# Moving the gate-times-value product of the scan input from the Vector engine to GpSimd, interleaved with GpSimd's power steps

A Trainium2 kernel in raw Bass, reviewed for correctness before it was run.

## The reference

~~~python
import numpy as np
import jax
import jax.numpy as jnp
def _softmax(x, axis=-1):
    return jax.nn.softmax(x, axis=axis)
def _gelu(x):
    return jax.nn.gelu(x, approximate=True)
def _silu(x):
    return jax.nn.silu(x)
def _sigmoid(x):
    return jax.nn.sigmoid(x)
def _layernorm(x, axis=-1, eps=1e-05):
    m = jnp.mean(x, axis=axis, keepdims=True)
    v = jnp.var(x, axis=axis, keepdims=True)
    return (x - m) / jnp.sqrt(v + eps)
def _scatter_add(tgt, idx, src, axis=0):
    return tgt.at[idx].add(src)
def _segment_sum(src, seg, n):
    return jax.ops.segment_sum(src, seg, n)
kernel_name = 'mk_sandwich_d1_jaxref_r4_552781'
def setup_inputs(seed: int=0):
    np.random.seed(seed)
    _w = jnp.asarray
    def _L0_attn_setup():
        import jax, jax.numpy as jnp
        import numpy as np
        B, S, D, M, TOPK = (4, 512, 256, 4, 2)
        def _linear_scan(x_scan, a):
            def combine(c1, c2):
                a1, x1 = c1
                a2, x2 = c2
                return (a1 * a2, a2 * x1 + x2)
            _, h = jax.lax.associative_scan(combine, (a, x_scan), axis=-2)
            return h
        key = jax.random.key(seed)
        ks = jax.random.split(key, 8)
        s = 1.0 / np.sqrt(D)
        return {'x': jax.random.normal(ks[0], (B, S, D), jnp.float32), 'Wg': jax.random.uniform(ks[1], (M, D, D), jnp.float32, -s, s), 'bg': jax.random.uniform(ks[2], (M, D), jnp.float32, -s, s), 'Wv': jax.random.uniform(ks[3], (M, D, D), jnp.float32, -s, s), 'bv': jax.random.uniform(ks[4], (M, D), jnp.float32, -s, s), 'Wd': jax.random.uniform(ks[5], (M, D, D), jnp.float32, -s, s), 'bd': jnp.ones((M, D), jnp.float32), 'gate_W': jax.random.uniform(ks[6], (D, M), jnp.float32, -s, s)}
    _L0_attn_in = _L0_attn_setup()
    def _L0_ffn_setup():
        import jax, jax.numpy as jnp
        import numpy as np
        B, S, D, H, E = (64, 256, 256, 64, 8)
        EPS = 1e-05
        key = jax.random.key(seed)
        ks = jax.random.split(key, 8)
        x = jax.random.normal(ks[0], (B, S, D), jnp.float32)
        return {'x': x, 'ln_g': jnp.ones((D,), jnp.float32), 'ln_b': jnp.zeros((D,), jnp.float32), 'bn_g': jnp.ones((D,), jnp.float32), 'bn_b': jnp.zeros((D,), jnp.float32), 'bn_mean': jax.random.normal(ks[1], (D,), jnp.float32) * 0.01, 'bn_var': jnp.ones((D,), jnp.float32), 'Wr': jax.random.normal(ks[2], (D, E), jnp.float32) * 0.02, 'br': jnp.zeros((E,), jnp.float32), 'W_down': jax.random.normal(ks[3], (E, D, H), jnp.float32) * 0.02, 'b_down': jnp.zeros((E, H), jnp.float32), 'W_up': jax.random.normal(ks[4], (E, H, D), jnp.float32) * 0.02, 'b_up': jnp.zeros((E, D), jnp.float32)}
    _L0_ffn_in = _L0_ffn_setup()
    _d = {'L0_attn_x': _L0_attn_in['x'], 'L0_attn_Wg': _L0_attn_in['Wg'], 'L0_attn_bg': _L0_attn_in['bg'], 'L0_attn_Wv': _L0_attn_in['Wv'], 'L0_attn_bv': _L0_attn_in['bv'], 'L0_attn_Wd': _L0_attn_in['Wd'], 'L0_attn_bd': _L0_attn_in['bd'], 'L0_attn_gate_W': _L0_attn_in['gate_W'], 'L0_ffn_ln_g': _L0_ffn_in['ln_g'], 'L0_ffn_ln_b': _L0_ffn_in['ln_b'], 'L0_ffn_bn_g': _L0_ffn_in['bn_g'], 'L0_ffn_bn_b': _L0_ffn_in['bn_b'], 'L0_ffn_bn_mean': _L0_ffn_in['bn_mean'], 'L0_ffn_bn_var': _L0_ffn_in['bn_var'], 'L0_ffn_Wr': _L0_ffn_in['Wr'], 'L0_ffn_br': _L0_ffn_in['br'], 'L0_ffn_W_down': _L0_ffn_in['W_down'], 'L0_ffn_b_down': _L0_ffn_in['b_down'], 'L0_ffn_W_up': _L0_ffn_in['W_up'], 'L0_ffn_b_up': _L0_ffn_in['b_up']}
    _x0 = _d['L0_attn_x']
    _d['L0_attn_x'] = jax.random.normal(jax.random.fold_in(jax.random.key(seed), 1), (8, 1024, 256), dtype=_x0.dtype)
    del _x0
    return _d
def reference(L0_attn_x, L0_attn_Wg, L0_attn_bg, L0_attn_Wv, L0_attn_bv, L0_attn_Wd, L0_attn_bd, L0_attn_gate_W, L0_ffn_ln_g, L0_ffn_ln_b, L0_ffn_bn_g, L0_ffn_bn_b, L0_ffn_bn_mean, L0_ffn_bn_var, L0_ffn_Wr, L0_ffn_br, L0_ffn_W_down, L0_ffn_b_down, L0_ffn_W_up, L0_ffn_b_up):
    def _L0_attn_ref(x, Wg, bg, Wv, bv, Wd, bd, gate_W):
        import jax, jax.numpy as jnp
        import numpy as np
        B, S, D, M, TOPK = (4, 512, 256, 4, 2)
        def _linear_scan(x_scan, a):
            def combine(c1, c2):
                a1, x1 = c1
                a2, x2 = c2
                return (a1 * a2, a2 * x1 + x2)
            _, h = jax.lax.associative_scan(combine, (a, x_scan), axis=-2)
            return h
        gate_logits = jnp.einsum('bsd,dm->bsm', x, gate_W)
        top_vals, top_idx = jax.lax.top_k(gate_logits, TOPK)
        weights = jax.nn.softmax(top_vals, axis=-1)
        g = jnp.einsum('bsd,mde->mbse', x, Wg) + bg[:, None, None, :]
        v = jnp.einsum('bsd,mde->mbse', x, Wv) + bv[:, None, None, :]
        d = jnp.einsum('bsd,mde->mbse', x, Wd) + bd[:, None, None, :]
        x_scan = jax.nn.sigmoid(g) * jnp.tanh(v)
        a = 0.001 + 0.998 * jax.nn.sigmoid(d)
        h = _linear_scan(x_scan, a)
        comb = jnp.sum(jax.nn.one_hot(top_idx, M, dtype=x.dtype) * weights[..., None], axis=-2)
        return jnp.einsum('bsm,mbsd->bsd', comb, h)
    def _L0_ffn_ref(x, ln_g, ln_b, bn_g, bn_b, bn_mean, bn_var, Wr, br, W_down, b_down, W_up, b_up):
        import jax, jax.numpy as jnp
        import numpy as np
        B, S, D, H, E = (64, 256, 256, 64, 8)
        EPS = 1e-05
        mu = jnp.mean(x, axis=-1, keepdims=True)
        var = jnp.var(x, axis=-1, keepdims=True)
        z = (x - mu) * jax.lax.rsqrt(var + EPS) * ln_g + ln_b
        z_sent = jnp.mean(z, axis=1)
        z_bn = (z_sent - bn_mean) * jax.lax.rsqrt(bn_var + EPS) * bn_g + bn_b
        probs = jax.nn.softmax(z_bn @ Wr + br, axis=-1)
        idx = jnp.argmax(probs, axis=-1)
        gate = jnp.take_along_axis(probs, idx[:, None], axis=1)[:, 0]
        h = jax.nn.relu(jnp.einsum('bsd,bdh->bsh', z, W_down[idx]) + b_down[idx][:, None, :])
        y = jnp.einsum('bsh,bhd->bsd', h, W_up[idx]) + b_up[idx][:, None, :]
        return y * gate[:, None, None]
    x = L0_attn_x
    x = x + _layernorm(_L0_attn_ref(_layernorm(x, axis=-1), L0_attn_Wg, L0_attn_bg, L0_attn_Wv, L0_attn_bv, L0_attn_Wd, L0_attn_bd, L0_attn_gate_W), axis=-1)
    x = x + _layernorm(_L0_ffn_ref(_layernorm(x, axis=-1), L0_ffn_ln_g, L0_ffn_ln_b, L0_ffn_bn_g, L0_ffn_bn_b, L0_ffn_bn_mean, L0_ffn_bn_var, L0_ffn_Wr, L0_ffn_br, L0_ffn_W_down, L0_ffn_b_down, L0_ffn_W_up, L0_ffn_b_up), axis=-1)
    return x
_drawn_inputs = setup_inputs
def setup_inputs(seed=0):
    import zlib
    import numpy as np
    out = dict(_drawn_inputs(seed))
    spreads = {'L0_attn_bd': (1.0, 0.2),
     'L0_ffn_ln_g': (1.0, 0.2),
     'L0_ffn_ln_b': (0.0, 0.532),
     'L0_ffn_bn_g': (1.0, 0.6),
     'L0_ffn_bn_b': (0.0, 2.0),
     'L0_ffn_bn_var': (1.0, 0.6),
     'L0_ffn_br': (0.0, 0.8),
     'L0_ffn_b_down': (0.0, 0.1),
     'L0_ffn_b_up': (0.0, 0.1)}
    factors = {'L0_attn_bg': 5.764, 'L0_ffn_bn_mean': 64.0, 'L0_ffn_Wr': 8.0}
    for name, (base, spread) in spreads.items():
        noise = np.random.default_rng([zlib.crc32(name.encode()), seed]).standard_normal(out[name].shape)
        drawn = base * np.exp(spread * noise) if base else spread * noise
        out[name] = jnp.asarray(drawn.astype(out[name].dtype))
    for name, factor in factors.items():
        out[name] = (out[name] * factor).astype(out[name].dtype)
    return out
~~~

## The kernel before

This version passed the check below.

Parts that the change does not touch are left out, as marked.

~~~python
from collections import namedtuple
from contextlib import ExitStack
import concourse.bass as bass
from concourse import mybir
ALU = mybir.AluOpType
ACT = mybir.ActivationFunctionType
AX = mybir.AxisListType
F32 = mybir.dt.float32
F16 = mybir.dt.float16
I32 = mybir.dt.int32
P = 128
EPS = 1e-5
X_SCALE = 2.0 ** 11
W_SCALE = 2.0 ** 8
H_SCALE = 2.0 ** 6
Q_W = 1 / (X_SCALE * W_SCALE)
GATE, DECAY, VALUE = range(3)
KINDS = (GATE, DECAY, VALUE)
BANKS = 3
CHUNK = 512
Batch = namedtuple("Batch", "n par cut")
Piece = namedtuple("Piece", "q plane c")
def mixer_kernel(nc, x, Wg, bg, Wv, bv, Wd, bd, gate_W, ln_g, ln_b, bn_g, bn_b, bn_mean, bn_var,
                 Wr, br, W_down, b_down, W_up, b_up, out):
    B, S, D = x.shape
    M = Wg.shape[0]
    E, _, H = W_down.shape
    KT = D // P
    T = S // P
    C = S // CHUNK
    PLANES = M * KT
    EVAC = PLANES * 3 * C
    assert KT == 2 and T == 8 and C == 2 and M == 4 and 2 * H == P and EVAC % BANKS == 0
    assert B % 2 == 0 and B >= 4
    BIAS = {GATE: 0, VALUE: PLANES, DECAY: 2 * PLANES}
    LN_G, LN_B, BN_G, BN_B, BN_MEAN, BN_VAR = (3 * PLANES + KT * j for j in range(6))
    B_DOWN = BN_VAR + KT
    VECS = B_DOWN + E
    UP1 = KT * 2 * H
    UP2 = UP1 + D
    HB = UP2 + D
    EXPERT = HB + 2
    x_t = x.rearrange("b (t p) d -> b p t d", p=P)
    out_t = out.rearrange("b (t p) d -> b p t d", p=P)
    comb_dram = nc.dram_tensor("comb_dram", [2, M * S], F32, kind="Internal").ap()
    with ExitStack() as ctx:
        def sb(name, shape, dt=F32):
            return ctx.enter_context(nc.sbuf_tensor(name, shape, dt))
        def sem(name):
            return ctx.enter_context(nc.semaphore(name))
# ... lines 51 to 75 left out
        uh, ul = u_split[:, 0], u_split[:, 1]
        gate_s = sb("gate_s", [P, 2, S])
        value_s = sb("value_s", [P, 2, S])
        decay_s = sb("decay_s", [P, 2, S])
        hid = sb("hid", [P, PLANES, S])
# ... lines 81 to 110 left out
        ps_main = ctx.enter_context(nc.psum_tensor("ps_main", [P, BANKS, CHUNK], F32))
        ps_aux = ctx.enter_context(nc.psum_tensor("ps_aux", [P, 4, CHUNK], F32))
        ps_misc = ctx.enter_context(nc.psum_tensor("ps_misc", [P, CHUNK], F32))
# ... lines 114 to 129 left out
        main_filled = sem("main_filled")
        main_read = sem("main_read")
        decay_ready = sem("decay_ready")
        input_ready = sem("input_ready")
        scanned = sem("scanned")
        carried = sem("carried")
# ... lines 136 to 145 left out
        comb_loaded = [sem(f"comb_loaded{m}") for m in range(M)]
        a_turned, a_link, a_root_in, a_root = sem("a_turned"), sem("a_link"), sem("a_root_in"), sem("a_root")
        resid_loaded, t_ready, t_link = sem("resid_loaded"), sem("t_ready"), sem("t_link")
        t_root_in, t_root, t_scaled, u_ready, u_turned = (
            sem("t_root_in"), sem("t_root"), sem("t_scaled"), sem("u_ready"), sem("u_turned"))
        u_first_ready = sem("u_first_ready")
        uh_ready, ul_ready = sem("uh_ready"), sem("ul_ready")
# ... lines 153 to 157 left out
        up_in_ready, up_done = sem("up_in_ready"), sem("up_done")
        y_link, y_root_in, y_root, out_link = sem("y_link"), sem("y_root_in"), sem("y_root"), sem("out_link")
        y_scaled = sem("y_scaled")
        y_normed = sem("y_normed")
        out_ready, out_stored = sem("out_ready"), sem("out_stored")
        MIX_LINKS, ROUTE_LINKS, STAT_LINKS, OUT_LINKS = 12, 14, 3, 1
# ... lines 164 to 173 left out
        def tile(t):
            return slice(t * P, (t + 1) * P)
        def chunks(c):
            return range(C) if c is None else (c,)
        def tokens(c):
# ... lines 179 to 185 left out
        def done(b, c=None):
            return C * b.n + (C if c is None else c + 1)
        def pieces(b):
            if b.cut:
                return [Piece(PLANES * c + p, p, c) for c in range(C) for p in range(PLANES)]
            return [Piece(p, p, None) for p in range(PLANES)]
        def banks(b):
            return [(pc, c, kind) for pc in pieces(b) for c in chunks(pc.c) for kind in KINDS]
        def banks_before(pc):
            return 3 * pc.q * (C if pc.c is None else 1)
        late_rows = x_in[:, 0]
        def staged(buf, pc, c):
            return buf[:, pc.q % 2, tokens(c) if pc.c is None else chunk(pc.q // 2 % 2)]
        def states(pc):
# ... lines 200 to 268 left out
            for a in range(2):
                sp.dma_start(up_stage[a * H:(a + 1) * H], W_up.rearrange("e h d -> h e d")
                             ).then_inc(experts_loaded, 16)
            for row in (64, 96):
                sp.dma_start(up_bias_stage[row:row + 1], b_up.rearrange("(a e) d -> a e d", a=1)
                             ).then_inc(experts_loaded, 16)
            for m in (2, 3):
                sp.wait_ge(w_hi_ready, 3 * (m - 1))
                sp.wait_ge(w_lo_ready, 3 * (m - 1))
                load_mixer(m)
            save_comb(first)
            for m in range(M):
                load_comb(first, m)
            sp.dma_start(resid[:, 0], x_t[0]).then_inc(resid_loaded, 16)
            def run(bt, nx, pv):
                if pv:
                    sp.wait_ge(experts_ready, 6)
                    load_resid(bt)
                    load_expert(pv)
                save_comb(nx)
                for m in range(M):
                    sp.wait_ge(weighed, PLANES * bt.n + KT * (m + 1))
                    load_comb(nx, m)
                if pv:
                    store(pv)
            def last(bt, pv):
                load_resid(bt)
                load_expert(pv)
                load_expert(bt)
                store(pv)
                for part in range(2 * C):
                    sp.wait_ge(out_ready, C * bt.n + part + 1)
                    s = slice(part * T // (2 * C), (part + 1) * T // (2 * C))
                    sp.dma_start(out_t[bt.n, :, s], t_rows(bt)[:, s]).then_inc(out_stored, 16)
                sp.wait_ge(out_stored, 16 * (B + 2 * C))
            iterations(sp, run, last)
        @block.gpsimd
        def _(pool):
            pool.memset(ident[:], 0.0).then_inc(ident_zero, 1)
            pool.wait_ge(ident_zero, 1)
            pool.affine_select(out=ident[:], in_=ident[:], compare_op=ALU.not_equal, fill=1.0, base=0,
                               pattern=[[-1, P]], channel_multiplier=1).then_inc(ident_ready, 1)
            pool.memset(neg_half[:], -0.5).then_inc(pool_consts, 1)
            pool.memset(ones[:], 1.0).then_inc(pool_consts, 1)
            for m in range(M):
                pool.memset(rank_init[:, :, m], float(M - 1 - m)).then_inc(pool_consts, 1)
            for e in range(E):
                pool.memset(order8[:, e:e + 1], float(E - e)).then_inc(pool_consts, 1)
            def power(key, ready, rooted, b, c=None):
                pool.wait_ge(ready, done(b, c))
                pool.tensor_tensor(root[key][:, span(c)], root_in[key][:, span(c)], neg_half[:, span(c)],
                                   ALU.pow).then_inc(rooted, units(c))
            pool.wait_ge(pool_consts, 2 + M + E)
            for c in range(C):
                power("x", x_root_in, x_root, Batch(0, 0, False), c)
            def bn_power():
                pool.wait_ge(bn_root_in, 1)
                pool.tensor_tensor(small[:, 1], small[:, 0], neg_half[:, 0:KT], ALU.pow).then_inc(bn_root, 1)
            def run(bt, nx, pv):
                if not pv:
                    bn_power()
                power("x", x_root_in, x_root, nx)
                if pv:
                    power("a", a_root_in, a_root, pv)
                if pv:
                    power("t", t_root_in, t_root, pv)
                if pv:
                    power("y", y_root_in, y_root, pv)
            def last(bt, pv):
                power("a", a_root_in, a_root, pv)
                power("t", t_root_in, t_root, pv)
                power("y", y_root_in, y_root, pv)
                for c in range(C):
                    power("a", a_root_in, a_root, bt, c)
                for c in range(C):
                    power("t", t_root_in, t_root, bt, c)
                for c in range(C):
                    power("y", y_root_in, y_root, bt, c)
            iterations(pool, run, last)
        @block.scalar
        def _(act):
            first = Batch(0, 0, False)
            def mixer_high(m):
                for kind in KINDS:
                    act.wait_ge(w_loaded[m][kind], 16)
                    act.activation(w_hi[:, 3 * m + kind], w_stage[:, m % 2, kind], ACT.Copy, scale=W_SCALE
                                   ).then_inc(w_hi_ready, 1)
            def high_x(nx, c=None):
                for cc in chunks(c):
                    for k in range(KT):
                        act.wait_ge(x_turned, KT * C * nx.n + KT * cc + k + 1)
                        act.activation(xh[:, nx.par, k, chunk(cc)], ps_aux[:, KT * cc + k], ACT.Copy
                                       ).then_inc(xh_ready, 1)
            def shares(nx):
                act.wait_ge(margin_ready, nx.n + 1)
                act.activation(share[:], margin[:], ACT.Sigmoid).then_inc(share_ready, 1)
            def evacuate(bt, i, bank, first):
                pc, c, kind = bank
                m, half = divmod(pc.plane, KT)
                col = BIAS[kind] + KT * m + half
                fresh = i - banks_before(pc) < 3
                behind = 3 if bt.cut and pc.q >= 2 else 1
                if fresh and not (first and pc.q < 2) and not (bt.cut and pc.q in (2, 3)):
                    if kind == GATE:
                        act.wait_ge(input_ready, PLANES * bt.n + pc.q - behind)
                    if kind == DECAY:
                        act.wait_ge(scanned, PLANES * bt.n + pc.q - behind)
                buf = {GATE: gate_s, DECAY: decay_s, VALUE: value_s}[kind]
                act.wait_ge(main_filled, EVAC * bt.n + i + 1)
                act.activation(staged(buf, pc, c), ps_main[:, i % BANKS],
                               ACT.Tanh if kind == VALUE else ACT.Sigmoid,
                               bias=vecs[:, col:col + 1], scale=Q_W).then_inc(main_read, 1)
                if kind == VALUE and c == chunks(pc.c)[-1]:
                    act.wait_ge(main_read, EVAC * bt.n + i)
                    d = staged(decay_s, pc, pc.c)
                    act.activation(d, d, ACT.Copy, bias=0.001, scale=0.998).then_inc(decay_ready, 1)
            def high_u(pv, c=None):
                for cc in chunks(c):
                    for k in range(KT):
                        act.wait_ge(u_turned, KT * C * pv.n + KT * cc + k + 1)
                        act.activation(uh[:, k, chunk(cc)], ps_aux[:, KT * cc + k], ACT.Copy,
                                       accum_out=u_sums[:, k, cc:cc + 1]).then_inc(uh_ready, 1)
            def router_sigmoids(pv):
                act.wait_ge(delta_ready, pv.n + 1)
                act.activation(r8[:, 1], r8[:, 0], ACT.Sigmoid)
                act.activation(r8[:, 2], r8[:, 0], ACT.Sigmoid, scale=-1.0).then_inc(sig_ready, 1)
            def hidden_part(pv, c):
                act.wait_ge(down_done, done(pv, c))
                act.activation(h32[H:P, chunk(c)], ps_aux[H:P, 2 + c], ACT.Identity,
                               bias=expert[H:P, HB:HB + 2].bitcast(F32), scale=Q_W * H_SCALE).then_inc(hp_ready, 1)
            def high_h(pv, c):
                act.wait_ge(h_ready, done(pv, c))
# ... lines 401 to 460 left out
            def last(bt, pv):
                for i, bank in enumerate(banks(bt)):
                    if i in (18, 19):
                        normalise_t(pv, tiles(i - 18))
                    if i >= EVAC - T + 1:
                        act.wait_ge(y_scaled, pv.n + 1)
                        scale_rows(pv, [i - (EVAC - T + 1)], late_rows)
                    if i in (23, 24):
                        high_u(pv, i - 23)
# ... lines 470 to 490 left out
        def _(dve):
# ... lines 492 to 526 left out
            def x_moments(nx, c=None):
                for cc in chunks(c):
                    dve.wait_ge(x_loaded[cc], 16 * nx.n + 16)
                moments_of("x", lambda t: x_in[:, nx.par, t], chunk_linker(x_link, STAT_LINKS, nx, c), x_root_in,
# ... lines 531 to 539 left out
            def scale_t(pv, c=None):
                shift_of("t", t_root, t_scaled, pv, c)
            def low_x(nx, c=None):
                for cc in chunks(c):
                    for k in range(KT):
                        dve.wait_ge(xh_ready, KT * C * nx.n + KT * cc + k + 1)
                        dve.tensor_tensor(xl[:, nx.par, k, chunk(cc)], ps_aux[:, KT * cc + k],
                                          xh[:, nx.par, k, chunk(cc)], ALU.subtract).then_inc(xl_ready, 1)
            def rank_mixers(nx):
                link = linker(mix_link, MIX_LINKS * nx.n)
                dve.wait_ge(gates_done, nx.n + 1)
                link(dve.tensor_scalar(logit[:], ps_gates[:, :, 0], Q_W, None, ALU.mult))
                link(dve.scalar_tensor_tensor(logit[:], ps_gates[:, :, 1], Q_W, logit[:], ALU.mult, ALU.add))
                b = beats[:].rearrange("p c t -> p t c")
                pairs, at = [], 0
                for d in range(1, M):
                    n = M - d
                    ins = dve.tensor_tensor(b[:, :, at:at + n], logit[:, :, 0:n], logit[:, :, d:M], ALU.is_ge)
                    pairs.append((d, n, at))
                    at += n
                link(ins)
                src = rank_init
                for d, n, at in pairs:
                    if d == 1:
                        dve.tensor_copy(rank[:, :, M - 1:M], rank_init[:, :, M - 1:M])
                    link(dve.tensor_tensor(rank[:, :, 0:n], src[:, :, 0:n], b[:, :, at:at + n], ALU.subtract))
                    link(dve.tensor_tensor(rank[:, :, d:M], rank[:, :, d:M], b[:, :, at:at + n], ALU.add))
                    src = rank
                link(dve.tensor_scalar(chosen[:], rank[:], 1.5, None, ALU.is_lt))
                link(dve.tensor_tensor(chosen_logit[:], chosen[:], logit[:], ALU.mult))
                link(dve.tensor_reduce(pair_sum[:], chosen_logit[:], AX.X, ALU.add))
                dve.scalar_tensor_tensor(margin[:], logit[:], 2.0, pair_sum[:].broadcast_to([P, T, M]),
                                         ALU.mult, ALU.subtract).then_inc(margin_ready, 1)
            def weights_of(nx):
                dve.wait_ge(share_ready, nx.n + 1)
                dve.tensor_tensor(comb[:].rearrange("p m t -> p t m"), share[:], chosen[:], ALU.mult
                                  ).then_inc(comb_ready, 1)
            def copy_weights(nx, first):
                dve.wait_ge(comb_turned, nx.n + 1)
                if not first:
                    dve.wait_ge(comb_saved, 16 * nx.n)
                dve.tensor_copy(comb_rows[:], ps_comb).then_inc(comb_copied, 1)
            def scan(bt, pc, first):
                dve.wait_ge(decay_ready, PLANES * bt.n + pc.q + 1)
                dve.wait_ge(input_ready, PLANES * bt.n + pc.q + 1)
                if not first:
                    dve.wait_ge(a_turned, C * bt.n)
                elif pc.plane == 6:
                    dve.wait_ge(experts_ready, 5)
                start = 0.0
                if pc.c:
                    dve.wait_ge(carried, pc.plane + 1)
                    start = carry[:, pc.plane:pc.plane + 1]
                dve.tensor_tensor_scan(states(pc), staged(decay_s, pc, pc.c), staged(value_s, pc, pc.c), start,
                                       ALU.mult, ALU.add).then_inc(scanned, 1)
            def weigh(bt, pc):
                m, half = divmod(pc.plane, KT)
                dve.wait_ge(scanned, PLANES * bt.n + pc.q + 1)
                if half == 0:
                    dve.wait_ge(comb_loaded[m], 16 * bt.n + 16)
                src = states(pc)
                if pc.c == 0:
                    dve.tensor_copy(carry[:, pc.plane:pc.plane + 1], src[:, CHUNK - 1:CHUNK]).then_inc(carried, 1)
                    dve.wait_ge(carried, pc.plane + 1)
                dve.tensor_tensor(src, src, comb_all[:, m, tokens(pc.c)], ALU.mult).then_inc(weighed, 1)
            def multiply(bt, pc):
                dve.wait_ge(main_read, EVAC * bt.n + banks_before(pc) + 3 * len(chunks(pc.c)))
                v = staged(value_s, pc, pc.c)
                dve.tensor_tensor(v, staged(gate_s, pc, pc.c), v, ALU.mult).then_inc(input_ready, 1)
            def a_moments(pv, c=None):
                dve.wait_ge(a_turned, done(pv, c))
                moments_of("a", lambda t: ps_tok[:, t], chunk_linker(a_link, STAT_LINKS, pv, c), a_root_in, pv, c)
            def residual(pv, c=None):
                shift_of("a", a_root, None, pv, c, 0.5)
                dve.wait_ge(resid_loaded, 16 * pv.n + 16)
                for t in tiles(c):
                    ins = dve.scalar_tensor_tensor(t_rows(pv)[:, t], ps_tok[:, t], root["a"][:, t:t + 1],
                                                   t_rows(pv)[:, t], ALU.mult, ALU.add)
                ins.then_inc(t_ready, units(c))
            def t_moments(pv, c=None):
                dve.wait_ge(t_ready, done(pv, c))
                moments_of("t", lambda t: t_rows(pv)[:, t], chunk_linker(t_link, STAT_LINKS, pv, c), t_root_in,
                           pv, c, EPS * EPS * D / (1.0 + EPS), (1.0 + EPS) / X_SCALE ** 2)
            def low_u(pv, c=None):
                for cc in chunks(c):
                    for k in range(KT):
                        dve.wait_ge(uh_ready, KT * C * pv.n + KT * cc + k + 1)
                        dve.tensor_tensor(ul[:, k, chunk(cc)], ps_aux[:, KT * cc + k], uh[:, k, chunk(cc)],
                                          ALU.subtract).then_inc(ul_ready, 1)
            def route_in(pv):
                link = linker(route_link, ROUTE_LINKS * pv.n)
                dve.wait_ge(uh_ready, KT * C * (pv.n + 1))
                link(dve.tensor_tensor(z_mean[:, 0], u_sums[:, :, 0], u_sums[:, :, 1], ALU.add))
                link(dve.tensor_tensor(z_mean[:, 1], z_mean[:, 0], route_mul[:], ALU.mult))
                link(dve.tensor_tensor(z_mean[:, 2], z_mean[:, 1], route_add[:], ALU.add))
                link(dve.tensor_scalar(z_wr[:, 0], wr[:, 0], z_mean[:, 2, 0:1], None, ALU.mult))
                dve.scalar_tensor_tensor(z_wr[:, 1], wr[:, 1], z_mean[:, 2, 1:2], z_wr[:, 0], ALU.mult, ALU.add
                                         ).then_inc(z_ready, 1)
            def route_logits(pv):
                link = linker(route_link, ROUTE_LINKS * pv.n + 4)
                dve.wait_ge(route_done, pv.n + 1)
                link(dve.tensor_tensor(r8[:, 3], ps_route, br_all[:], ALU.add))
                link(dve.tensor_reduce(r1[:, 0:1], r8[:, 3], AX.X, ALU.max))
                dve.tensor_scalar(r8[:, 0], r8[:, 3], r1[:, 0:1], None, ALU.subtract).then_inc(delta_ready, 1)
            def route_pick(pv):
                link = linker(route_link, ROUTE_LINKS * pv.n + 6)
                dve.wait_ge(sig_ready, pv.n + 1)
                link(dve.reciprocal(r8[:, 4], r8[:, 2]))
                link(dve.tensor_tensor(r8[:, 5], r8[:, 4], r8[:, 1], ALU.mult))
                link(dve.tensor_reduce(r1[:, 1:2], r8[:, 5], AX.X, ALU.add))
                link(dve.reciprocal(r1[:, 2:3], r1[:, 1:2]))
                link(dve.tensor_scalar(r8[:, 6], r8[:, 5], r1[:, 2:3], None, ALU.mult))
                link(dve.tensor_reduce(r1[:, 3:4], r8[:, 6], AX.X, ALU.max))
                link(dve.scalar_tensor_tensor(r8[:, 7], r8[:, 6], r1[:, 3:4], order8[:], ALU.is_equal, ALU.mult))
                dve.tensor_reduce(r1[:, 4:5], r8[:, 7], AX.X, ALU.max).then_inc(index_ready, 1)
                dve.wait_ge(index_ready, 2 * pv.n + 1)
                dve.tensor_scalar(index[:], r1[:, 4:5], -1.0, float(E), ALU.mult, ALU.add).then_inc(index_ready, 1)
                link(dve.reciprocal(r1[:, 5:6], r1[:, 3:4]))
                dve.scalar_tensor_tensor(r1[:, 6:7], r1[:, 5:6], EPS * D * (H_SCALE * W_SCALE) ** 2, r1[:, 5:6],
                                         ALU.mult, ALU.mult)
            def join_h(pv, c):
                dve.wait_ge(hp_ready, done(pv, c))
                dve.scalar_tensor_tensor(h32[0:H, chunk(c)], ps_aux[0:H, 2 + c], Q_W * H_SCALE, h32[H:P, chunk(c)],
                                         ALU.mult, ALU.add).then_inc(h_ready, 1)
            def low_h(pv, c=None):
                for cc in chunks(c):
                    dve.wait_ge(hh_ready, done(pv, cc))
                dve.tensor_copy(up_in2[0:H, tokens(c)], up_in1[0:H, tokens(c)])
                dve.scalar_tensor_tensor(up_in1[H:P, tokens(c)], h32[0:H, tokens(c)], 0.0, up_in1[0:H, tokens(c)],
                                         ALU.max, ALU.subtract).then_inc(up_in_ready, units(c))
            def y_moments(pv, c=None):
                dve.wait_ge(up_done, done(pv, c))
                moments_of("y", lambda t: ps_tok[:, t], chunk_linker(y_link, STAT_LINKS, pv, c), y_root_in, pv, c,
                           r1[:, 6:7])
            def scale_y(pv, c=None):
                link = chunk_linker(out_link, OUT_LINKS, pv, c)
                s = span(c)
                dve.wait_ge(y_root, done(pv, c))
                link(dve.scalar_tensor_tensor(shift["y"][:, s], moments["y"][:, 0, s], -0.5, root["y"][:, s],
                                              ALU.mult, ALU.mult))
# ... lines 680 to 699 left out
            scale_x(first, 0)
            normalise("x", x_in[:, 0], x_scaled, x_normed, first, 0)
            x_moments(first, 1)
            low_x(first, 0)
            scale_x(first, 1)
            normalise("x", x_in[:, 0], x_scaled, x_normed, first, 1)
            low_matrix(0, DECAY)
            dve.wait_ge(vecs_turned, 1)
            dve.tensor_copy(vecs[:], ps_vecs).then_inc(vecs_ready, 1)
            low_matrix(0, VALUE)
            low_x(first, 1)
            dve.wait_ge(gw_hi_ready, 1)
            dve.scalar_tensor_tensor(gw[:, :, 1], gw_stage[:], W_SCALE, gw[:, :, 0], ALU.mult, ALU.subtract
                                     ).then_inc(gw_lo_ready, 1)
            dve.wait_ge(pool_consts, 2 + M + E)
            def prepare_router(link):
                dve.wait_ge(vecs_ready, 1)
                v = {k: vecs[:, c:c + KT] for k, c in (("g", LN_G), ("b", LN_B), ("bg", BN_G), ("bb", BN_B),
                                                       ("mean", BN_MEAN), ("var", BN_VAR))}
                dve.tensor_scalar(small[:, 0], v["var"], EPS, None, ALU.add).then_inc(bn_root_in, 1)
                dve.wait_ge(bn_root, 1)
                link(dve.tensor_tensor(small[:, 2], small[:, 1], v["bg"], ALU.mult))
                link(dve.tensor_tensor(small[:, 3], v["b"], v["mean"], ALU.subtract))
                link(dve.tensor_tensor(small[:, 4], small[:, 3], small[:, 2], ALU.mult))
                link(dve.tensor_tensor(route_add[:], small[:, 4], v["bb"], ALU.add))
                link(dve.scalar_tensor_tensor(route_mul[:], small[:, 2], 1 / (X_SCALE * S), v["g"], ALU.mult, ALU.mult))
            def prepare_down(link, k):
                dve.wait_ge(experts_loaded, 16 * 8)
                if k == 0:
                    link(dve.tensor_scalar(small[:, 5], vecs[:, LN_G:LN_G + KT], W_SCALE, None, ALU.mult))
                hi = experts[:, :, (2 * k) * H:(2 * k + 1) * H]
                lo = experts[:, :, (2 * k + 1) * H:(2 * k + 2) * H]
                w = down_stage[:, :, k, 0:H]
                link(dve.tensor_scalar(hi, w, small[:, 5, k:k + 1], None, ALU.mult))
                dve.scalar_tensor_tensor(lo, w, small[:, 5, k:k + 1], hi, ALU.mult, ALU.subtract
                                         ).then_inc(experts_ready, 1)
            def prepare_up(link):
                up1 = experts[:, :, UP1:UP2]
                up2 = experts[:, :, UP2:HB]
                link(dve.tensor_scalar(up1, up_stage, W_SCALE, None, ALU.mult))
                dve.scalar_tensor_tensor(up2[0:H], up_stage[0:H], W_SCALE, up1[0:H], ALU.mult, ALU.subtract
                                         ).then_inc(experts_ready, 1)
            def prepare_up_biases(link):
                up2 = experts[:, :, UP2:HB]
                for row in (64, 96):
                    r = slice(row, row + 1)
                    ins = dve.tensor_scalar(up2[r], up_bias_stage[r], W_SCALE, None, ALU.mult)
                    if row == 64:
                        ins.then_inc(experts_ready, 1)
                link(ins)
                dve.scalar_tensor_tensor(up2[r], up_bias_stage[r], W_SCALE, up2[r], ALU.mult, ALU.subtract
                                         ).then_inc(experts_ready, 1)
            def prepare_hidden_biases(link):
                dve.wait_ge(bias_turned, 1)
                link(dve.tensor_tensor(r8[:, 0], ps_bias, vecs[:, B_DOWN:B_DOWN + E], ALU.add))
                dve.tensor_scalar(experts[:, :, HB:HB + 2].bitcast(F32).rearrange("p e a -> p (e a)"), r8[:, 0],
                                  H_SCALE, None, ALU.mult).then_inc(experts_ready, 1)
            def piece(b, pc, first=False, between=None):
                multiply(b, pc)
                scan(b, pc, first)
                if between:
                    between()
                weigh(b, pc)
            def run(bt, nx, pv):
                pcs = pieces(bt)
                if pv:
                    x_moments(nx)
                    a_moments(pv)
                else:
                    prep = linker(prep_link, 0)
                    mixer_low(1)
                    rank_mixers(bt)
                    weights_of(bt)
                    prepare_router(prep)
                    dve.wait_ge(rows_zero, 1)
                    for row in (64, 96):
                        dve.memset(up_in2[row:row + 1, :], H_SCALE).then_inc(consts, 1)
                    copy_weights(bt, True)
                    mixer_low(2)
                piece(bt, pcs[0], pv is None)
                if pv:
                    residual(pv)
                    t_moments(pv)
                else:
                    prepare_down(prep, 0)
                    mixer_low(3)
                    x_moments(nx)
                piece(bt, pcs[1], pv is None, between=(lambda: scale_t(pv)) if pv else None)
                piece(bt, pcs[2], pv is None, between=lambda: scale_x(nx))
                if pv:
                    route_in(pv)
                    low_u(pv)
                    route_logits(pv)
                    route_pick(pv)
                piece(bt, pcs[3], pv is None)
                low_x(nx)
                if pv:
                    for c in range(C):
                        join_h(pv, c)
                piece(bt, pcs[4], pv is None)
                if pv:
                    low_h(pv)
                else:
                    prepare_down(prep, 1)
                rank_mixers(nx)
                piece(bt, pcs[5], pv is None)
                if pv:
                    y_moments(pv)
                else:
                    prepare_up(prep)
                    prepare_up_biases(prep)
                weights_of(nx)
                piece(bt, pcs[6], pv is None, between=(lambda: scale_y(pv)) if pv else None)
                copy_weights(nx, False)
                if not pv:
                    prepare_hidden_biases(prep)
                piece(bt, pcs[7], pv is None)
                if pv:
                    finish(pv)
            def last(bt, pv):
                pcs = pieces(bt)
                a_moments(pv)
                piece(bt, pcs[0])
                residual(pv)
                piece(bt, pcs[1])
                t_moments(pv)
                piece(bt, pcs[2])
                scale_t(pv)
                for q in (3, 4, 5):
                    piece(bt, pcs[q])
                route_in(pv)
                piece(bt, pcs[6])
                route_logits(pv)
                low_u(pv)
                route_pick(pv)
                piece(bt, pcs[7])
                for q in (8, 9):
                    piece(bt, pcs[q])
                for c in range(C):
                    join_h(pv, c)
                low_h(pv)
                piece(bt, pcs[10])
                y_moments(pv)
                piece(bt, pcs[11])
                scale_y(pv)
                for q in (12, 13):
                    piece(bt, pcs[q])
                a_moments(bt, 0)
                piece(bt, pcs[14])
                piece(bt, pcs[15])
                residual(bt, 0)
                a_moments(bt, 1)
                t_moments(bt, 0)
                residual(bt, 1)
                scale_t(bt, 0)
                t_moments(bt, 1)
                scale_t(bt, 1)
                normalise("t", t_rows(bt), t_scaled, u_ready, bt, 1)
                low_u(bt, 0)
                route_in(bt)
                low_u(bt, 1)
                route_logits(bt)
                route_pick(bt)
                finish_late(pv, None)
                for c in range(C):
                    join_h(bt, c)
                    low_h(bt, c)
                for c in range(C):
                    y_moments(bt, c)
                for c in range(C):
                    scale_y(bt, c)
                for c in range(C):
                    finish_late(bt, c)
            iterations(dve, run, last)
        @block.tensor
        def _(pe):
            def turn_rows(ready, c):
                for cc in chunks(c):
                    for k in range(KT):
                        for t in tiles(cc):
                            ins = pe.transpose(ps_aux[:, KT * cc + k, tile(t % (T // C))],
                                               normed[:, t, k * P:(k + 1) * P], ident[:])
                        ins.then_inc(ready, 1)
            def turn_x(nx, c=None):
                pe.wait_ge(x_normed, done(nx, c))
                turn_rows(x_turned, c)
            def gates(nx):
                pe.wait_ge(xh_ready, KT * C * (nx.n + 1))
                pe.wait_ge(xl_ready, KT * C * (nx.n + 1))
                for t in range(T):
                    n = 0
                    for k in range(KT):
                        for v in (xh, xl):
                            ins = pe.matmul(ps_gates[:, t].rearrange("p a m -> p (a m)"), v[:, nx.par, k, tile(t)],
                                            gw[:, k].rearrange("p a m -> p (a m)"),
                                            start=(n == 0), stop=(n == 2 * KT - 1))
                            n += 1
                ins.then_inc(gates_done, 1)
            def turn_weights(nx):
                pe.wait_ge(comb_ready, nx.n + 1)
                pe.transpose(ps_comb, comb[:].rearrange("p m t -> p (m t)"), ident[:]).then_inc(comb_turned, 1)
            def product(bt, i, bank, first):
                pc, c, kind = bank
                m, half = divmod(pc.plane, KT)
                if pc.plane == 0 and kind == GATE:
                    pe.wait_ge(xh_ready, KT * C * bt.n + KT * (c + 1))
                    pe.wait_ge(xl_ready, KT * C * bt.n + KT * (c + 1))
                if first and half == 0 and c == 0:
                    pe.wait_ge(w_hi_ready, 3 * m + kind + 1)
                    pe.wait_ge(w_lo_ready, 3 * m + kind + 1)
                if not (first and i < BANKS):
                    pe.wait_ge(main_read, EVAC * bt.n + i - BANKS + 1)
                n = 0
                for k in range(KT):
# ... lines 914 to 927 left out
            TURNS = {0: (0, 1, 2, 3), 1: (4, 5, 6), 3: (7,)}
# ... lines 929 to 1033 left out
_INS = ["L0_attn_x", "L0_attn_Wg", "L0_attn_bg", "L0_attn_Wv", "L0_attn_bv", "L0_attn_Wd", "L0_attn_bd",
# ... lines 1035 to 1037 left out
def kernel(**inputs):
# ... lines 1039 to 1043 left out
    for name in _INS:
        a = np.ascontiguousarray(inputs[name])
        arrays[f"in_{name}"] = a
        args.append(nc.dram_tensor(f"in_{name}", a.shape, mybir.dt.from_np(a.dtype), kind="ExternalInput").ap())
    shape = inputs["L0_attn_x"].shape
    args.append(nc.dram_tensor("out", shape, F32, kind="ExternalOutput").ap())
# ... lines 1050 to 1053 left out
~~~

## The change

The Vector engine carries the scans, weighting, moments and low-part splits, so the elementwise product `sigmoid(g) * tanh(v)` is handed to GpSimd, which otherwise only sets up constants and runs the `pow` steps. GpSimd performs `multiply` for each piece in order, with the x, a, t and y powers slotted between products to match the Vector engine's schedule. Scans still start from `input_ready`, now raised by GpSimd. Only the final piece of the last batch stays on the Vector engine, to keep the tail short.

~~~diff
--- before.py
+++ after.py
@@ -323,24 +323,40 @@
                 power("x", x_root_in, x_root, Batch(0, 0, False), c)
             def bn_power():
                 pool.wait_ge(bn_root_in, 1)
                 pool.tensor_tensor(small[:, 1], small[:, 0], neg_half[:, 0:KT], ALU.pow).then_inc(bn_root, 1)
+            def multiply(bt, pc):
+                pool.wait_ge(main_read, EVAC * bt.n + banks_before(pc) + 3 * len(chunks(pc.c)))
+                v = staged(value_s, pc, pc.c)
+                pool.tensor_tensor(v, staged(gate_s, pc, pc.c), v, ALU.mult).then_inc(input_ready, 1)
             def run(bt, nx, pv):
                 if not pv:
                     bn_power()
                 power("x", x_root_in, x_root, nx)
                 if pv:
                     power("a", a_root_in, a_root, pv)
+                for p in (0, 1):
+                    multiply(bt, pieces(bt)[p])
                 if pv:
                     power("t", t_root_in, t_root, pv)
+                for p in (2, 3, 4, 5):
+                    multiply(bt, pieces(bt)[p])
                 if pv:
                     power("y", y_root_in, y_root, pv)
+                for p in (6, 7):
+                    multiply(bt, pieces(bt)[p])
             def last(bt, pv):
+                pcs = pieces(bt)
                 power("a", a_root_in, a_root, pv)
-                power("t", t_root_in, t_root, pv)
-                power("y", y_root_in, y_root, pv)
-                for c in range(C):
-                    power("a", a_root_in, a_root, bt, c)
+                for pc in pcs[:-1]:
+                    multiply(bt, pc)
+                    if pc.q == 1:
+                        power("t", t_root_in, t_root, pv)
+                    if pc.q == 14:
+                        power("a", a_root_in, a_root, bt, 0)
+                    if pc.q == 11:
+                        power("y", y_root_in, y_root, pv)
+                power("a", a_root_in, a_root, bt, 1)
                 for c in range(C):
                     power("t", t_root_in, t_root, bt, c)
                 for c in range(C):
                     power("y", y_root_in, y_root, bt, c)
@@ -602,9 +618,9 @@
                     dve.tensor_copy(carry[:, pc.plane:pc.plane + 1], src[:, CHUNK - 1:CHUNK]).then_inc(carried, 1)
                     dve.wait_ge(carried, pc.plane + 1)
                 dve.tensor_tensor(src, src, comb_all[:, m, tokens(pc.c)], ALU.mult).then_inc(weighed, 1)
             def multiply(bt, pc):
-                dve.wait_ge(main_read, EVAC * bt.n + banks_before(pc) + 3 * len(chunks(pc.c)))
+                dve.wait_ge(main_read, EVAC * bt.n + banks_before(pc) + 3)
                 v = staged(value_s, pc, pc.c)
                 dve.tensor_tensor(v, staged(gate_s, pc, pc.c), v, ALU.mult).then_inc(input_ready, 1)
             def a_moments(pv, c=None):
                 dve.wait_ge(a_turned, done(pv, c))
@@ -754,9 +770,8 @@
                 link(dve.tensor_tensor(r8[:, 0], ps_bias, vecs[:, B_DOWN:B_DOWN + E], ALU.add))
                 dve.tensor_scalar(experts[:, :, HB:HB + 2].bitcast(F32).rearrange("p e a -> p (e a)"), r8[:, 0],
                                   H_SCALE, None, ALU.mult).then_inc(experts_ready, 1)
             def piece(b, pc, first=False, between=None):
-                multiply(b, pc)
                 scan(b, pc, first)
                 if between:
                     between()
                 weigh(b, pc)
@@ -845,8 +860,9 @@
                 for q in (12, 13):
                     piece(bt, pcs[q])
                 a_moments(bt, 0)
                 piece(bt, pcs[14])
+                multiply(bt, pcs[15])
                 piece(bt, pcs[15])
                 residual(bt, 0)
                 a_moments(bt, 1)
                 t_moments(bt, 0)
~~~

## The check

The check is the build for the chip, then a run in the instruction-level simulator with its race detector on. The run must end, and the outputs must be finite and agree with the reference within bounds. The ways it can end:

A. it passes
B. a data race: two accesses to the same memory (SBUF, PSUM or DRAM) that nothing orders, a PSUM bank conflict among them
C. a semaphore race: a wait that different increments can meet, or an increment or clear that is not ordered with a wait and can change what the wait sees
D. deadlock or hang: instructions wait on each other for ever, whether the build finds the cycle, the simulator stops, or the run times out
E. NaN or inf turns up in an output or on the way
F. wrong values: finite, but they differ from the reference by more than the check allows
G. a read of memory that was never written or still holds another tile's data, or an access out of bounds
H. the build refuses the kernel: no space, an operand or instruction that the hardware rules do not allow, or a check of the builder such as low-precision accumulation
I. the chip stops the program with an error

## The review, before the run

**Order of GpSimd against Vector (most risk).** Each engine runs its own stream in order, so every new GpSimd product is held behind the `power` calls written before it. Each trip shape has to be checked.

*Steady trip (`pv` set).*
- Vector runs `x_moments(nx)`, `a_moments(pv)`, then piece 0. GpSimd runs power x, power a, then products 0 and 1, so both powers have their inputs before piece 0 is needed.
- `t_moments(pv)` precedes piece 1. Its power follows product 1, and `scale_t` runs after scan 1.
- `y_moments(pv)` follows piece 5. Power y follows product 5, and `scale_y` runs after scan 6. No cycle.

*Last trip.*
- Power t sits after product 1, and `t_moments(pv)` comes after piece 1.
- Power y sits after product 11, and `y_moments(pv)` comes before piece 11.
- Power a for chunk 0 sits after product 14, and `a_moments(bt, 0)` comes before piece 14. No cycle.

*First trip (`pv` is None).*
- GpSimd runs `bn_power()`, then `power("x", x_root_in, x_root, nx)`, then products 0 and 1.
- The power waits on `x_root_in` for `done(nx)`. With `nx.n = 1` and C = 2 that is 2*1 + 2 = 4.
- The two prologue calls for batch 0 bring `x_root_in` only to 2. The other two counts come from `x_moments(nx)`.
- In the Vector `run`, the `else` branch places `x_moments(nx)` after `piece(bt, pcs[0], pv is None)`, behind `prepare_down(prep, 0)` and `mixer_low(3)`.
- `piece` now begins with `scan`, which does `dve.wait_ge(input_ready, PLANES * bt.n + pc.q + 1)`, here 1.
- The only increment that can make it 1 is GpSimd's product 0, which stands behind the power waiting for 4.

Vector therefore waits for `input_ready` 1 while GpSimd waits for `x_root_in` 4, and each is the other's producer. `bn_power()` does not interfere, because `prepare_router` comes before piece 0. The DVE-only marking `multiply(bt, pcs[15])` is in `last` and gives no escape in the first trip. In the old version Vector did product 0 itself, so the late `x_moments(nx)` was harmless. This spot deserves the least trust.

**`input_ready` counts.** GpSimd raises it 8 times per ordinary batch. In the last batch it raises it 15 times and Vector adds the sixteenth. Vector's increment follows scan 14, which waited for the fifteenth, so the two producers are ordered.

**`gate_s`.** ACT refills it for piece q after `act.wait_ge(input_ready, PLANES * bt.n + pc.q - behind)`. That covers GpSimd's read of the same slot: `behind` is 1 for whole pieces and 3 for the four half slots of the cut batch.

**`value_s`.** ACT fills it, GpSimd multiplies in place and Vector scans it. GpSimd waits for `banks_before(pc) + 3 * len(chunks(pc.c))`, which is 6 banks per whole piece and 3 per cut piece. ACT refills it after the DECAY bank's `scanned` wait, which stands earlier in its stream. Safe.

**`decay_s`.** `scan` still waits for `decay_ready`. Unchanged.

**Vector `multiply`.** The wait became `+ 3`. Its only caller passes `pcs[15]`, a cut piece with one chunk, so the value is the same.

**Legality and numerics.** Both operands and the output are fp32 in SBUF, so the rule in the Trainium skill's "GPSIMD Engine Reference" that this engine cannot reach PSUM is respected. The product is elementwise on the same partitions, so no core reads another's partitions. The arithmetic is unchanged.

**Parts not shown.** The body of `iterations` is omitted, but `pv is None` marking the first trip, `rank_mixers(bt)` used only there, and the batch-0 prologue all fix `nx` as batch 1.

Chances: A 2%, B 2%, C 1%, D 92%, E 0.5%, F 1%, G 0.5%, H 0.5%, I 0.5%.

Forecast: D

## The result

The version deadlocked.

~~~text
DeadlockException: Deadlock detected!
simulate(): machine quiescent with 41 timeline(s) still parked — deadlock:
  core 0 I-103: parked on SemWait { wait: SyncWait { sync_type: semaphore, id: 155, ant_name: Some("comb_copied"), wait_mode: sem_ge_imm, wait_value: Some(2), wait_reg: None }, receive_overhead_ns: 0 }
  core 0 I-1750: parked on SemWait { wait: SyncWait { sync_type: semaphore, id: 135, ant_name: Some("input_ready"), wait_mode: sem_ge_imm, wait_value: Some(1), wait_reg: None }, receive_overhead_ns: 7 }
  core 0 I-1752: parked on DeviceAcquire { device: Engine { engine: DVE, component: WAIT_STAGE }, role: OTHER, parts: DeviceParts { mask: 65535, mode: 0 } }
  core 0 I-3256: parked on DeviceAcquire { device: Engine { engine: PE, component: WAIT_STAGE }, role: OTHER, parts: DeviceParts { mask: 65535, mode: 0 } }
  core 0 I-3256: parked on SemWait { wait: SyncWait { sync_type: semaphore, id: 133, ant_name: Some("main_read"), wait_mode: sem_ge_imm, wait_value: Some(13), wait_reg: None }, receive_overhead_ns: 29 }
  core 0 I-3257: parked on DeviceAcquire { device: Engine { engine: PE, component: WAIT_STAGE }, role: OTHER, parts: DeviceParts { mask: 65535, mode: 0 } }
  core 0 I-3258: parked on DeviceAcquire { device: Engine { engine: PE, component: WAIT_STAGE }, role: OTHER, parts: DeviceParts { mask: 65535, mode: 0 } }
  core 0 I-3259: parked on DeviceAcquire { device: Engine { engine: PE, component: WAIT_STAGE }, role: OTHER, parts: DeviceParts { mask: 65535, mode: 0 } }
  core 0 I-325: parked on SemWait { wait: SyncWait { sync_type: semaphore, id: 142, ant_name: Some("x_root_in"), wait_mode: sem_ge_imm, wait_value: Some(4), wait_reg: None }, receive_overhead_ns: 8 }
  core 0 I-3260: parked on DeviceAcquire { device: Engine { engine: PE, component: WAIT_STAGE }, role: OTHER, parts: DeviceParts { mask: 65535, mode: 0 } }
  core 0 I-3261: parked on DeviceAcquire { device: Engine { engine: PE, component: WAIT_STAGE }, role: OTHER, parts: DeviceParts { mask: 65535, mode: 0 } }
  core 0 I-3263: parked on DeviceAcquire { device: Engine { engine: PE, component: WAIT_STAGE }, role: OTHER, parts: DeviceParts { mask: 65535, mode: 0 } }
  core 0 I-3264: parked on DeviceAcquire { device: Engine { engine: PE, component: WAIT_STAGE }, role: OTHER, parts: DeviceParts { mask: 65535, mode: 0 } }
  core 0 I-3270: parked on DeviceAcquire { device:
~~~

## The repair

A later version passed the same check. Against the failing version:

~~~diff
--- before.py
+++ after.py
@@ -318,50 +318,37 @@
                 pool.wait_ge(ready, done(b, c))
                 pool.tensor_tensor(root[key][:, span(c)], root_in[key][:, span(c)], neg_half[:, span(c)],
                                    ALU.pow).then_inc(rooted, units(c))
             pool.wait_ge(pool_consts, 2 + M + E)
             for c in range(C):
                 power("x", x_root_in, x_root, Batch(0, 0, False), c)
             def bn_power():
                 pool.wait_ge(bn_root_in, 1)
                 pool.tensor_tensor(small[:, 1], small[:, 0], neg_half[:, 0:KT], ALU.pow).then_inc(bn_root, 1)
-            def multiply(bt, pc):
-                pool.wait_ge(main_read, EVAC * bt.n + banks_before(pc) + 3 * len(chunks(pc.c)))
-                v = staged(value_s, pc, pc.c)
-                pool.tensor_tensor(v, staged(gate_s, pc, pc.c), v, ALU.mult).then_inc(input_ready, 1)
             def run(bt, nx, pv):
                 if not pv:
                     bn_power()
-                power("x", x_root_in, x_root, nx)
-                if pv:
+                if pv:
+                    power("x", x_root_in, x_root, nx)
                     power("a", a_root_in, a_root, pv)
-                for p in (0, 1):
-                    multiply(bt, pieces(bt)[p])
+                if not pv:
+                    power("x", x_root_in, x_root, nx)
                 if pv:
                     power("t", t_root_in, t_root, pv)
-                for p in (2, 3, 4, 5):
-                    multiply(bt, pieces(bt)[p])
                 if pv:
                     power("y", y_root_in, y_root, pv)
-                for p in (6, 7):
-                    multiply(bt, pieces(bt)[p])
             def last(bt, pv):
                 pcs = pieces(bt)
                 power("a", a_root_in, a_root, pv)
-                for pc in pcs[:-1]:
-                    multiply(bt, pc)
-                    if pc.q == 1:
-                        power("t", t_root_in, t_root, pv)
-                    if pc.q == 14:
-                        power("a", a_root_in, a_root, bt, 0)
-                    if pc.q == 11:
-                        power("y", y_root_in, y_root, pv)
-                power("a", a_root_in, a_root, bt, 1)
+                power("t", t_root_in, t_root, pv)
+                power("y", y_root_in, y_root, pv)
+                for c in range(C):
+                    power("a", a_root_in, a_root, bt, c)
                 for c in range(C):
                     power("t", t_root_in, t_root, bt, c)
                 for c in range(C):
                     power("y", y_root_in, y_root, bt, c)
             iterations(pool, run, last)
         @block.scalar
         def _(act):
             first = Batch(0, 0, False)
             def mixer_high(m):
@@ -613,19 +600,19 @@
                 dve.wait_ge(scanned, PLANES * bt.n + pc.q + 1)
                 if half == 0:
                     dve.wait_ge(comb_loaded[m], 16 * bt.n + 16)
                 src = states(pc)
                 if pc.c == 0:
                     dve.tensor_copy(carry[:, pc.plane:pc.plane + 1], src[:, CHUNK - 1:CHUNK]).then_inc(carried, 1)
                     dve.wait_ge(carried, pc.plane + 1)
                 dve.tensor_tensor(src, src, comb_all[:, m, tokens(pc.c)], ALU.mult).then_inc(weighed, 1)
             def multiply(bt, pc):
-                dve.wait_ge(main_read, EVAC * bt.n + banks_before(pc) + 3)
+                dve.wait_ge(main_read, EVAC * bt.n + banks_before(pc) + 3 * len(chunks(pc.c)))
                 v = staged(value_s, pc, pc.c)
                 dve.tensor_tensor(v, staged(gate_s, pc, pc.c), v, ALU.mult).then_inc(input_ready, 1)
             def a_moments(pv, c=None):
                 dve.wait_ge(a_turned, done(pv, c))
                 moments_of("a", lambda t: ps_tok[:, t], chunk_linker(a_link, STAT_LINKS, pv, c), a_root_in, pv, c)
             def residual(pv, c=None):
                 shift_of("a", a_root, None, pv, c, 0.5)
                 dve.wait_ge(resid_loaded, 16 * pv.n + 16)
                 for t in tiles(c):
@@ -765,18 +752,19 @@
                 link(ins)
                 dve.scalar_tensor_tensor(up2[r], up_bias_stage[r], W_SCALE, up2[r], ALU.mult, ALU.subtract
                                          ).then_inc(experts_ready, 1)
             def prepare_hidden_biases(link):
                 dve.wait_ge(bias_turned, 1)
                 link(dve.tensor_tensor(r8[:, 0], ps_bias, vecs[:, B_DOWN:B_DOWN + E], ALU.add))
                 dve.tensor_scalar(experts[:, :, HB:HB + 2].bitcast(F32).rearrange("p e a -> p (e a)"), r8[:, 0],
                                   H_SCALE, None, ALU.mult).then_inc(experts_ready, 1)
             def piece(b, pc, first=False, between=None):
+                multiply(b, pc)
                 scan(b, pc, first)
                 if between:
                     between()
                 weigh(b, pc)
             def run(bt, nx, pv):
                 pcs = pieces(bt)
                 if pv:
                     x_moments(nx)
                     a_moments(pv)
@@ -855,19 +843,18 @@
                 low_h(pv)
                 piece(bt, pcs[10])
                 y_moments(pv)
                 piece(bt, pcs[11])
                 scale_y(pv)
                 for q in (12, 13):
                     piece(bt, pcs[q])
                 a_moments(bt, 0)
                 piece(bt, pcs[14])
-                multiply(bt, pcs[15])
                 piece(bt, pcs[15])
                 residual(bt, 0)
                 a_moments(bt, 1)
                 t_moments(bt, 0)
                 residual(bt, 1)
                 scale_t(bt, 0)
                 t_moments(bt, 1)
                 scale_t(bt, 1)
                 normalise("t", t_rows(bt), t_scaled, u_ready, bt, 1)
~~~

## Which parts matter

Each of these was run through the same check:

- the repair without its part at lines 327 to 330 (from `def multiply(bt, pc):`) of the failing version: passed the check
- only the part of the repair at lines 774 to 774 (from `scan(b, pc, first)`) of the failing version: failed with a data race ("RaceCondition: Single-core race (core 0) / READ(gate_s) without proper synchronization with prior op WRITE(gate_s) which is Activation instruction #39, but this READ is only synchronized with Activation instructions through #38. / Prior Instruction I-586 : ACT Activation wait:S[main_filled]>=16 out=[dt.float32@gate_s_set+512:[[2048, 128], [1, 512]]] in=[dt.float32@ps_main_set:[[1536, 128], [1, 512]], dt.float32@vecs_set+2:[[44, 128], [1, 1]], 0.0000019073486328125, 0] func=ActivationFunctionType.Sigmoid  update:S[main_read]++1")
- the repair without its part at lines 622 to 622 (from `dve.wait_ge(main_read, EVAC * bt.n + banks_before(pc) + 3)`) of the failing version: failed with a data race ("RaceCondition: Single-core race (core 0) / READ(gate_s) without proper synchronization with prior op WRITE(gate_s) which is Activation instruction #39, but this READ is only synchronized with Activation instructions through #38. / Prior Instruction I-472 : ACT Activation wait:S[main_filled]>=16 out=[dt.float32@gate_s_set+512:[[2048, 128], [1, 512]]] in=[dt.float32@ps_main_set:[[1536, 128], [1, 512]], dt.float32@vecs_set+2:[[44, 128], [1, 1]], 0.0000019073486328125, 0] func=ActivationFunctionType.Sigmoid  update:S[main_read]++1")
- the repair without its part at lines 864 to 864 (from `multiply(bt, pcs[15])`) of the failing version: failed with a data race ("RaceCondition: Single-core race (core 0) / READ(value_s) without proper synchronization with prior op WRITE(value_s) which is DVE instruction #1121, but this READ is only synchronized with DVE instructions through #1119. / Prior Instruction I-2885 : DVE TensorTensor wait:S[main_read]>=384 out=[dt.float32@value_s_set+1536:[[2048, 128], [1, 512]]] in=[dt.float32@gate_s_set+1536:[[2048, 128], [1, 512]], dt.float32@value_s_set+1536:[[2048, 128], [1, 512]]] op=AluOpType.mult  update:S[input_ready]++1")
- only the part of the repair at lines 334 to 346 (from `power("x", x_root_in, x_root, nx)`) of the failing version: deadlocked, as before
- only the part of the repair at lines 350 to 358 (from `for pc in pcs[:-1]:`) of the failing version: deadlocked, as before

## Why

**The fault.** In the first trip two engines each wait for work that the other has written later in its own stream.

On GpSimd, with `pv` None, `run` has this order:

- `bn_power()`
- `power("x", x_root_in, x_root, nx)`
- the loop `for p in (0, 1):` with `multiply(bt, pieces(bt)[p])`

The power waits for `done(nx)`. With C = 2 and `nx.n` = 1 that is 2*1 + 2 = 4. The first `input_ready` increment stands behind that wait.

On the Vector engine, the change removed `multiply(b, pc)` from `piece`, so a piece now begins with `scan`. The order in the `else` path is `piece(bt, pcs[0], pv is None)`, then `prepare_down(prep, 0)`, `mixer_low(3)`, `x_moments(nx)`. Scan 0 waits for `input_ready` at 8*0 + 0 + 1 = 1. The batch-1 `x_root_in` increments come from `x_moments(nx)`, which stands behind that wait.

So Vector waits for GpSimd's product 0, and GpSimd waits for Vector's later moments.

**The message.** `input_ready` 1 is I-1750, with I-1752 queued behind it in the DVE wait stage. `x_root_in` 4 is I-325.

The other semaphore waits printed follow from these two. ACT's gate bank 12 (piece 2) needs `input_ready` 0 + 2 - 1 = 1, so only banks 0 to 11 are evacuated. PE's product 15 needs `main_read` 15 - 3 + 1 = 13, which is I-3256. The `comb_copied` 2 wait needs `copy_weights(nx, False)`, far later on Vector.

**The repair.** It puts every product back on Vector. `multiply(b, pc)` at line 774 makes Vector its own producer of `input_ready`, so product 0 no longer depends on GpSimd and `x_moments(nx)` is reached. That removes the cycle itself, by giving up the move. The split `if pv` / `if not pv` around the x power leaves the order as it was.

**What the partial runs show.**

- Line 774 alone ends in a race, not a deadlock. The writer waits for `main_filled>=16`, so it is bank 15: piece 2, chunk 1, GATE. The stall had stopped evacuation at bank 12, so the run got past it. The `+ 3` wait of Vector's `multiply` (15 for piece 2, while bank 15 gives count 16) and GpSimd's products remain in this variant, so it is no fix.
- Without line 622, Vector's product of piece 2 waits for 12 + 3 = 15, while bank 15 gives count 16. The `+ 3` suited its one caller, the cut piece 15. The wider wait is needed once `piece` calls `multiply` on whole pieces; the `+ 3` had no part in the deadlock.
- Without line 864, piece 15 of batch 7 is multiplied twice on Vector (`main_read>=384` is 48*7 + 45 + 3). The next reader of `value_s` is not ordered after the write named. Also no part of the deadlock.
- Lines 334 to 346 alone still deadlock: they remove GpSimd's products from `run`, and nothing else raises `input_ready` before `last`.
- Lines 350 to 358 alone still deadlock: they touch only `last`, which is never reached.
- The unused GpSimd `multiply` (lines 327 to 330) may stay; that run passed.

**A smaller repair that keeps the move** (not run): in the first trip, let GpSimd do product 0 before `power("x", x_root_in, x_root, nx)`. Vector could then pass piece 0 and reach `x_moments(nx)`, which stands before piece 1.

**Not settled.** The failing version stopped in its first trip, so no run shows whether the move holds in steady trips or in `last`. The printed lines do not say why the two `gate_s` race reports name piece 2 rather than an earlier piece.

## On a chip

Yes. The code's own semaphore waits form the cycle, so the engines would park in the same way and the execute would run into its timeout. The Trainium skill's "Debugging Trainium Hangs" lists an unsatisfiable set of semaphore waits among the causes of a hang; no run on a chip is shown.

## The review in hindsight

The review was right, in both place and letter. The deciding step was to check every trip shape separately and, for the first one, to set GpSimd's order beside Vector's: "In the Vector `run`, the `else` branch places `x_moments(nx)` after `piece(bt, pcs[0], pv is None)`". With the count 2*1 + 2 = 4 it named both waits, `input_ready` 1 and `x_root_in` 4, exactly as the tool printed them. It also saw why the earlier version tolerated the late `x_moments(nx)`.

Its remark that the `+ 3` wait keeps its value because its only caller passes a cut piece with one chunk fits the runs: with `piece` calling `multiply` again, that line raced.

One small imprecision, without effect: it gives `behind` as "3 for the four half slots of the cut batch", while the code uses 3 only for `pc.q >= 2`.

## What to carry to other kernels

When work moves from one engine to another, every wait already standing ahead of its new place in the receiving stream becomes a condition for that work. For each trip shape, the first and last included, lay the two streams side by side and check that no such wait is raised only after the point where the old engine now waits. Here the steady `run` called `x_moments(nx)` before piece 0 and the first trip after it, and the first trip deadlocked. A wait narrowed for one remaining caller must be checked again when other callers return; the repair run with `+ 3` left in place raced.
